# A change to a kernel

A Trainium2 kernel in Tile for eight cores. Each change is traced through the code before it is run; then its result is given, and at the end why.

## The inputs

From the reference program:

~~~python
kernel_name = 'mk_conv_seq_d2_conv_nchw256_8c8d96'
~~~

The reference program's inputs, by name, type and shape, before any split over the cores:

~~~text
x: bfloat16 [4, 256, 64, 64]
L0_conv_w1: bfloat16 [128, 256, 7, 7]
L0_conv_b1: bfloat16 [128]
L0_conv_w2: bfloat16 [49, 128, 1, 1]
L0_conv_b2: bfloat16 [49]
L1_conv_w1: bfloat16 [64, 256, 1, 1]
L1_conv_g1: bfloat16 [64]
L1_conv_b1: bfloat16 [64]
L1_conv_w2: bfloat16 [64, 64, 3, 3]
L1_conv_g2: bfloat16 [64]
L1_conv_b2: bfloat16 [64]
L1_conv_w3: bfloat16 [256, 64, 1, 1]
L1_conv_g3: bfloat16 [256]
L1_conv_b3: bfloat16 [256]
~~~

## The kernel

This version passes the check below. Parts that the changes do not touch are left out, as marked.

~~~python
from contextlib import ExitStack
import ml_dtypes
import numpy as np
from concourse import bass, mybir
from concourse.kernels.custom_comms.operand import get_peer_info
from concourse.libnrt import ArmIdentity
BF = mybir.dt.bfloat16
F32 = mybir.dt.float32
ALU = mybir.AluOpType
ACT = mybir.ActivationFunctionType
ET = mybir.EngineType
AX = mybir.AxisListType
EPS = 1e-5
PAIRS = [((1, 1), (1, 2)), ((2, 1), (2, 2)), ((1, 3), (2, 3)), ((3, 1), (3, 2)), ((3, 3),)]
NT = {1: 4, 2: 4, 3: 3}
BOTH, TOP, BOT = 0, 1, 2
PHASE = {
    (0, 0): [(0, BOTH), (1, BOTH)],
    (0, 1): [(0, BOT), (1, BOT), (2, BOTH)],
    (1, 0): [(1, BOTH), (3, BOTH)],
    (1, 1): [(1, BOT), (2, BOT), (3, BOT), (4, BOTH)],
}
def input_shard_spec():
    return {
        "x": (("core_a", "core_b"), None, None, None),
        "L0_conv_w1": (None, "hbm", None, None),
    }
def _consts():
    bf = ml_dtypes.bfloat16
    ident = np.eye(128, dtype=np.float32)
    zsel = np.zeros((128, 8, 15, 32), np.float32)
    for u in range(7):
# ... lines 33 to 43 left out
    for k in range(49):
        fold[k, BOTH, k] = fold[64 + k, BOTH, k] = 1
        fold[k, TOP, k] = 1
        fold[64 + k, BOT, k] = 1
    cb = np.concatenate([ident, mask.reshape(128, 32), fold.reshape(128, 147)], 1).astype(bf)
    f2 = np.tile(np.eye(64, dtype=np.float32), (2, 2))
    selp = np.zeros((128, 3), np.float32)
# ... lines 51 to 53 left out
    for p in range(2):
        for r in range(8):
            for slot in range(2):
# ... lines 57 to 59 left out
                sel3[p, 7 * r + 2 * t + 1 : 7 * r + 2 + 5 * t, 3 * slot + 2] = n
    cf = np.stack([np.concatenate([ident, f2, selp, sel3[p]], 1) for p in range(2)]).astype(np.float32)
    hm = np.ones((2, 128, 2), np.float32)
    hm[0, 64:, 0] = 0
    hm[1, :64, 1] = 0
    return cb, cf, zsel[:49].reshape(49, -1).astype(bf), hm
def kernel(tc, ins, outs):
# ... lines 67 to 76 left out
    half = pid % 2
    pp = es.enter_context(tc.sbuf_pool(name="persist", bufs=1))
    RN = [pp.tile([128, 3, 512 * n], BF, name=f"near{k}") for k, n in enumerate((1, 1, 2, 2, 2))]
    RF = [pp.tile([128, 4, 512], BF, name=f"far{k}") for k in range(8)]
    ev = [pp.tile([16 if i < 2 else 56, 128], F32, name=f"every{i}") for i in range(3)]
    W1 = pp.tile([128, 49, 64], BF, name="W1")
    EH = [pp.tile([128, 64], F32, name=f"eh{i}") for i in range(2)]
# ... lines 84 to 92 left out
    cb = pp.tile([128, 128 + 32 + 147], BF, name="cb")
    cf = pp.tile([128, 256 + 9], F32, name="cf")
    zs = pp.tile([49, 8, 15, 32], BF, name="zs")
    hmask = pp.tile([128, 2], F32, name="hmask_t")
    ident = cb[:, 0:128]
    mask = cb[:, 128:160].rearrange("p (a b) -> p a b", a=2)
    fold = cb[:, 160:307].rearrange("p (a b) -> p a b", a=3)
    identf, foldf, selp, sel3 = cf[:, 0:128], cf[:, 128:256], cf[:, 256:259], cf[:, 259:265]
    xT = pp.tile([128, 4, 6, 256], BF, name="xT")
    w2T = pp.tile([128, 64], BF, name="w2T")
    w2Tp = pp.tile([128, 128], BF, name="w2Tp")
    bcol = pp.tile([128, 1], F32, name="bcol")
    w1cT = pp.tile([128, 2, 64], BF, name="w1cT")
    w3T = pp.tile([128, 256], BF, name="w3T")
    dgG = pp.tile([128, 2, 128], BF, name="dgG")
    w3dz = pp.tile([128, 2, 2, 128], BF, name="w3dz")
    w3z = pp.tile([128, 2, 256], BF, name="w3z")
    WB = pp.tile([128, 2, 3, 128], BF, name="WB")
    gb = pp.tile([128, 8], F32, name="gb")
    wp = es.enter_context(tc.sbuf_pool(name="wpool", bufs=2))
    dp = es.enter_context(tc.sbuf_pool(name="dpool", bufs=1))
    ps = es.enter_context(tc.psum_pool(name="ps", bufs=1))
    psB = es.enter_context(tc.psum_pool(name="psB", bufs=3))
    wide = []
    fixed = {}
    def bank(name, dt=F32):
        if name in fixed:
            return ps.tile([128, 512], dt, name=name, tag=fixed[name])
        if wide:
            wide.append(0)
            i = len(wide) % 5
            if i < 2:
                return ps.tile([128, 512 if dt == F32 else 1024], dt, name=name, tag=f"acc{i}")
        return psB.tile([128, 512 if dt == F32 else 1024], dt, name=name, tag="b")
    acc = {}
    wz = pp.tile([128, 512], BF, name="wz")
    epst = pp.tile([128, 1], F32, name="epst")
    def warm(n):
        b = bank("warm")
        for _ in range(n):
            nc.tensor.matmul(b[:], wz[:, 0:128], wz[:], start=True, stop=True)
    early_cm = tc.sbuf_pool(name="early", bufs=1)
    ep = early_cm.__enter__()
    xr = [ep.tile([128, 48, 64], BF, name=f"xr{m}") for m in range(2)]
    ras = [
# ... lines 138 to 152 left out
    def block(slot):
        return bass.ds(128 - half * 128 if slot else half * 128, 128)
    def load_x(m):
        nc.sync.dma_start(
            out=xr[m][:, bass.ds(8 - 6 * half, 38), :],
            in_=x[0, block(m), bass.ds(half * 26, 38), :],
        )
    w1d = ins["L0_conv_w1"]
    w1t = ep.tile([128, 128, 49], BF, name="w1raw")
    def load_w1(c0, c1):
        nc.sync.dma_start(
            out=w1t[:, c0:c1].rearrange("o c t -> o (c t)"),
            in_=w1d[:, c0:c1].rearrange("o c u v -> o (c u v)"),
        )
    w2raw = ep.tile([49, 128], BF, name="w2raw")
    b1c = ep.tile([128, 1], BF, name="b1c")
    b2c = ep.tile([128, 1], BF, name="b2c")
# ... lines 170 to 180 left out
    w1c = ep.tile([64, 256], BF, name="w1c")
# ... lines 182 to 186 left out
    w2c = ep.tile([64, 64, 9], BF, name="w2c")
# ... lines 188 to 190 left out
    w3c = ep.tile([128, 2, 64], BF, name="w3c")
# ... lines 192 to 198 left out
    gbr = ep.tile([128, 8], BF, name="gbr")
    for i, nm in enumerate(("g1", "b1", "g2", "b2")):
        for h in range(2):
            nc.sync.dma_start(
                out=gbr[h * 64 : h * 64 + 64, i : i + 1],
                in_=ins["L1_conv_" + nm].rearrange("(o a) -> o a", a=1),
            )
    for i, nm in enumerate(("g3", "b3")):
        for m in range(2):
            nc.sync.dma_start(
# ... lines 209 to 211 left out
    dummy = ep.tile([128, 1], F32, name="dummy")
    nc.scalar.copy(dummy[:], epst[:])
    warm(9)
    pw = bank("pw2", BF)
    nc.tensor.transpose(pw[:, 0:49], w2raw[:, :], ident[0:49, 0:49])
    nc.vector.tensor_copy(w2T[:, 0:49], pw[:, 0:49])
    nc.vector.tensor_copy(w2Tp[:, 64:113], pw[:, 0:49])
    def make_bias():
        pb = bank("pbias")
        nc.tensor.matmul(pb[:, 0:1], w2Tp[:], b1c[:], start=True, stop=True)
        nc.vector.tensor_tensor(bcol[:], pb[:, 0:1], b2c[:], ALU.add)
    G = {}
    W = [wp.tile([128, 49, 64], BF, name="W0", bufs=1), W1]
    nc.gpsimd.memset(W[0][:, :, 49:64], 0.0)
    def fuse(groups):
        for g in groups:
            if g < 5:
                b = ps.tile([128, 512], F32, name="pfuse", tag=f"acc{g}")
            else:
                b = bank("pfuse")
            n = min(8, 49 - 8 * g)
            for t in range(n):
                nc.tensor.matmul(
                    b[:, t * 64 : t * 64 + 64], w1t[:, :, 8 * g + t], w2T[:], start=True, stop=True
                )
            dst = W[0][:, 8 * g : 8 * g + n, 0:49]
            nc.scalar.copy(dst, b[:, 0 : n * 64].rearrange("p (t k) -> p t k", k=64)[:, :, 0:49])
    def send_weights():
        for arm in tc.SwitchCoreId([ET.Pool], n=128):
            peer = by_logical[arm.logical ^ 1]
            info = get_peer_info(arm.pa, peer.pa)
            cc.remote_dma(
                W[1][:].rearrange("p t k -> p (t k)"),
                W[0][:].rearrange("p t k -> p (t k)"),
                remote_sem=sem_w,
                pid=info.peer_pid,
                routing_id=info.peer_routing_id,
                dma_engine_mask=info.peer_dma_mask,
            )
    GE = {}
    def fuse_sums(m, part):
        wv = W[m][:].rearrange("p (u v) k -> p u v k", u=7)
        add = nc.vector.tensor_tensor
        def pairsum(name, n, bufs=2):
            return wp.tile([128, n, 3, 64], BF, name=name, bufs=bufs)
        if part == -1:
            ge = pairsum("GE", 4, 1)
            GE[m] = ge
            add(ge[:, 0:4:2], wv[:, 0:7:4, 0:6:2], wv[:, 0:7:4, 1:6:2], ALU.add)
        elif part == 0:
            ge = GE[m]
            add(ge[:, 1:4:2], wv[:, 2:7:4, 0:6:2], wv[:, 2:7:4, 1:6:2], ALU.add)
            xs = wp.tile([128, 2, 7, 64], BF, name="XS")
            add(xs[:], wv[:, 0:7:4], wv[:, 2:7:4], ALU.add)
            gx = pairsum("GX", 2, 1)
            add(gx[:], xs[:, :, 0:6:2], xs[:, :, 1:6:2], ALU.add)
            G[m, 1] = [(wv[:, 0], ge[:, 0]), (wv[:, 4], ge[:, 2])], [(wv[:, 2], ge[:, 1]), (wv[:, 6], ge[:, 3])], [
                (xs[:, 0], gx[:, 0]),
                (xs[:, 1], gx[:, 1]),
            ]
        elif part == 1:
            us = wp.tile([128, 3, 7, 64], BF, name="US")
            add(us[:], wv[:, 0:6:2], wv[:, 1:6:2], ALU.add)
            gu = pairsum("GU", 3, 1)
            add(gu[:], us[:, :, 0:6:2], us[:, :, 1:6:2], ALU.add)
            lvl2(m, 2, 2, (1,))
            zs_ = wp.tile([128, 2, 7, 64], BF, name="ZS")
            add(zs_[:, 0], us[:, 0], us[:, 1], ALU.add)
            add(zs_[:, 1], us[:, 2], wv[:, 6], ALU.add)
            gz = pairsum("GZ", 2, 1)
            add(gz[:], zs_[:, :, 0:6:2], zs_[:, :, 1:6:2], ALU.add)
            G[m, 2] = [(us[:, 0], gu[:, 0]), (us[:, 2], gu[:, 2])], [(us[:, 1], gu[:, 1]), G[m, 1][1][1]], [
                (zs_[:, 0], gz[:, 0]),
                (zs_[:, 1], gz[:, 1]),
            ]
        else:
            x3 = wp.tile([128, 7, 64], BF, name="X3")
            add(x3[:], wv[:, 1], wv[:, 3], ALU.add)
            go = pairsum("GO", 3)
            add(go[:], wv[:, 1:7:2, 0:6:2], wv[:, 1:7:2, 1:6:2], ALU.add)
            g3 = pairsum("G3", 1)
            add(g3[:, 0], x3[:, 0:6:2], x3[:, 1:6:2], ALU.add)
            G[m, 3] = [(wv[:, 1], go[:, 0]), (wv[:, 5], go[:, 2])], [(wv[:, 3], go[:, 1])], [
                (x3, g3[:, 0]),
                (wv[:, 5], go[:, 2]),
            ]
    def weight(m, a, b, psi, n, mv):
        if psi >= 3:
            psi, n = ((0, 0), (1, 0), (0, 1))[n]
        row, g = G[m, a][psi][n]
        if b == 2:
            return row[:, 6] if mv == 3 else g[:, mv]
        return row[:, 2 * mv + (b == 3)]
    D = {}
    OB = {1: 6, 2: 6, 3: 5}
    def blocks(t, a):
        ob = OB[a]
        return t[:, 0 : 11 if a < 3 else 10], t[:, 0:5], t[:, 1 : ob], t[:, ob : ob + 5]
    def dtag(m, a, b):
        if 3 not in (a, b):
            return f"D{a}{b}"
        if a == 3 and b < 3:
            return f"D{1 + m}{b}"
        return f"D{min(a, 2) if b == 3 and a < 3 else a}3_{m}"
    def rows(m, a):
        xm = xr[m][:, 2:46].rearrange("p (i f) w -> p i f w", f=4)
        t = ras[m][a - 1]
        for par in range(2):
            o = par * OB[a]
            n = 5 if par or a == 3 else 6
            dst = t[:, o : o + n, :, 6:70]
            lo = slice(par, par + 2 * n - 1, 2)
            hi = slice(par + 1, par + 2 * n, 2)
            if a == 1:
                nc.vector.tensor_tensor(dst, xm[:, lo, 0:2, :], xm[:, lo, 2:4, :], ALU.subtract)
            elif a == 2:
                nc.scalar.copy(dst, xm[:, lo, 2:4, :])
            else:
                nc.vector.tensor_tensor(dst, xm[:, hi, 0:2, :], xm[:, lo, 2:4, :], ALU.subtract)
    def cols(m, a, b, eng=None):
        eng = eng or nc.vector
        d = dp.tile([128, 11, 4, 19], BF, name=f"D{a}{b}", tag=dtag(m, a, b) + ("x" if (m, a, b) == (1, 2, 1) else ""))
        n = 11 if a < 3 else 10
        src = ras[m][a - 1][:, 0:n].rearrange("p i h w -> p (i h) w").rearrange("p g (j f) -> p g f j", f=4)
        dst = d[:, 0:n].rearrange("p i (h w) j -> p (i h) w j", h=2)
        def tap(off, cnt=19):
            return src[:, :, off % 4 : off % 4 + 2, off // 4 : off // 4 + cnt]
        if b == 1:
            eng.tensor_tensor(dst, tap(0), tap(2), ALU.subtract)
        else:
            nc.gpsimd.memset(d[:, :, :, 18:19], 0.0)
            eng.tensor_tensor(dst[:, :, :, 0:18], tap(4, 18), tap(2, 18), ALU.subtract)
        D[m, a, b] = d
    def lvl2(m, a, b, which=(0, 1), eng=None):
        eng = eng or nc.vector
        src = ras[m][a - 1] if b == 2 else D[m, a, b][:]
        v = src.rearrange("p i c j -> p i (c j)")
        ob = OB[a]
        n3 = ob - 1
        w = 152 if b == 2 else 76
        for psi in which:
            n = n3 if psi else 5
            d = dp.tile([128, 5, w], BF, name=f"E{a}{b}{psi}", tag=f"E{psi}" + dtag(m, a, b))
            eng.tensor_tensor(d[:, 0:n], v[:, psi : psi + n], v[:, ob : ob + n], ALU.subtract)
            D[m, a, b, psi] = d
# ... lines 357 to 371 left out
    def make_xT(m):
        xv = xr[m].rearrange("p (r h) (w f) -> p h f r w", h=2, f=2)
        for c in range(4):
            if m == 0 and c == 3:
                b = ps.tile([128, 1024], BF, name="pxT", tag="acc2")
            else:
                b = bank("pxT", BF)
            for k in range(6):
                for q in range(4):
                    nc.tensor.transpose(
                        b[32 * q : 32 * q + 32, k * 128 : k * 128 + 128], xv[:, c // 2, c % 2, 4 * k + q, :], ident
                    )
            dst = xT[:, c, :, m * 128 : m * 128 + 128]
            src = b[:, 0:768].rearrange("p (k c) -> p k c", k=6)
            if (m and c % 2) or c == 3:
                nc.vector.tensor_copy(dst, src)
            else:
                nc.scalar.copy(dst, src)
    TAG13 = ("acc0", "acc2", "acc3", "acc0", "acc2")
    SLOT2 = (("a", 0), ("a", 1), ("b", 0), ("c", 0))
    TAG2 = {"a": "acc1", "b": "acc4", "c": "acc1"}
    acc2 = {}
    NH = {1: (2, 2, 2), 2: (2, 2, 2), 3: (2, 1, 2)}
    def accv(k, h, b, psi):
        if psi == 2:
            g, half2 = SLOT2[k]
            v = acc2[g][h * 64 : h * 64 + 64, 256 * half2 : 256 * half2 + 256]
        else:
            v = acc[k][h * 64 : h * 64 + 64, :].rearrange("p (k s x) -> p k s x", k=4, s=2)[:, :, psi % 3]
            if b == 2:
                return v.rearrange("p k (h f j) -> p k h f j", h=2, f=2)
            return v.rearrange("p k (c j) -> p k c j", c=4)
        if b == 2:
            return v.rearrange("p (g f j) -> p g f j", f=2, j=16)
        return v.rearrange("p (k c j) -> p k c j", c=4, j=16)
    started = set()
    def conv(m, k, lo=0, hi=None):
        if k not in acc:
            acc[k] = ps.tile([128, 512], F32, name=f"acc{k}", tag=TAG13[k])
            if k < 4 and SLOT2[k][0] not in acc2:
                g = SLOT2[k][0]
                acc2[g] = ps.tile([128, 512], F32, name=f"accP{k}", tag=TAG2[g])
        taps = [
            [(p, psi, n, mv) for psi in range(3) for n in range(NH[p[0]][psi]) for mv in range(NT[p[1]])]
            for p in PAIRS[k]
        ]
        if len(taps) == 2:
            seq = [(h, *t) for both in zip(*taps) for h, t in enumerate(both)]
        else:
            seq = [
                (i % 2, (3, 3), 3 + so, mu, mv)
                for i, (so, mu, mv) in enumerate((so, mu, mv) for so in range(2) for mu in range(3) for mv in range(3))
            ]
        for i, (h, (a, b), psi, n, mv) in enumerate(seq):
            if not lo <= i < (len(seq) if hi is None else hi):
                continue
            key = (h, SLOT2[k][0] if psi == 2 else k)
            dst = accv(k, h, b, psi)
            mov = moving(m, a, b, psi, n, mv)
            if b == 2 and psi != 2:
                mov = mov.rearrange("p (k h) f j -> p k h f j", h=2)
            nc.tensor.matmul(
                dst,
                weight(m, a, b, psi, n, mv),
                mov,
                start=key not in started,
                stop=m == 1,
                skip_group_check=True,
            )
            started.add(key)
    w3d = ep.tile([128, 2, 2, 64], BF, name="w3d")
    def prep():
        w2d = ep.tile([64, 9, 2, 64], BF, name="w2d")
        for h in range(2):
            nc.scalar.copy(w3d[:, :, h, :], w3c[:])
        for h in range(2):
            nc.scalar.copy(w2d[:, :, h, :], w2c[:].rearrange("o i t -> o t i"))
        pw1 = bank("pw1c", BF)
        for m in range(2):
            nc.tensor.transpose(
                pw1[:, m * 64 : m * 64 + 64], w1c[:, m * 128 : m * 128 + 128], ident[0:64, 0:64]
            )
        nc.scalar.copy(w1cT[:].rearrange("p m o -> p (m o)"), pw1[:, 0:128])
        pw2 = bank("pw2c", BF)
        for t in range(9):
            nc.tensor.transpose(
                pw2[:, t * 64 : t * 64 + 64], w2d[:, t].rearrange("o h i -> o (h i)"), ident[0:64, 0:64]
            )
        tv = pw2[:, 0:576].rearrange("p (y x o) -> p y x o", y=3, x=3)
        nc.scalar.copy(WB[0:64, 0, :, 0:64], tv[0:64, 1])
        nc.scalar.copy(WB[0:64, 0, :, 64:128], tv[0:64, 0])
        nc.scalar.copy(WB[0:64, 1, :, 64:128], tv[0:64, 2])
        nc.scalar.copy(WB[64:128, 0, :, 0:64], tv[64:128, 0])
        nc.scalar.copy(WB[64:128, 1, :, 0:64], tv[64:128, 2])
        nc.scalar.copy(WB[64:128, 1, :, 64:128], tv[64:128, 1])
    def prep3():
        pw3 = bank("pw3c", BF)
        for m in range(2):
            nc.tensor.transpose(
                pw3[:, m * 128 : m * 128 + 128], w3d[:, m].rearrange("o h c -> o (h c)"), ident
            )
        nc.scalar.copy(w3T[:], pw3[:, 0:256])
    P = {}
    def evacP(k):
        p = RN[k][:, 2, :] if k < 2 else lp.tile([128, 512], BF, name=f"P{k}")[:]
        if k == 4:
            nc.scalar.copy(p, acc[k][:])
            P[k] = p
            return
        p2 = dp.tile([128, 256], F32, name="pair2", bufs=2)
        g, half2 = SLOT2[k]
        src = acc2[g][:, 256 * half2 : 256 * half2 + 256]
        if k == 1:
            nc.scalar.activation(p2[:], src, ACT.Identity, bias=bcol[:])
        else:
            nc.scalar.copy(p2[:], src)
        nc.vector.tensor_tensor(
            p.rearrange("p (k s x) -> p k s x", k=4, s=2),
            acc[k][:].rearrange("p (k s x) -> p k s x", k=4, s=2),
            p2[:].rearrange("p (k x) -> p k x", k=4).unsqueeze(2).to_broadcast([128, 4, 2, 64]),
            ALU.add,
        )
        P[k] = p
    rows(0, 1)
    rows(0, 2)
    cols(0, 2, 1, nc.gpsimd)
    lvl2(0, 2, 2, (0,), nc.gpsimd)
    nc.gpsimd.memset(WB[:], 0.0)
    nc.gpsimd.memset(w3dz[:], 0.0)
    nc.gpsimd.memset(w3z[:], 0.0)
    cols(0, 1, 1)
    lvl2(0, 1, 1)
    lvl2(0, 1, 2)
    cols(0, 1, 3, nc.gpsimd)
    fixed["warm"] = "acc4"
    warm(3)
    make_xT(0)
    warm(4)
    fixed.clear()
    lvl2(0, 2, 1)
    fuse((0, 3, 4, 1, 5, 6, 2))
    send_weights()
    fuse_sums(0, -1)
    rows(1, 1)
    fuse_sums(0, 0)
    conv(0, 0)
    fuse_sums(0, 1)
    rows(1, 2)
    prep()
    make_bias()
    conv(0, 1)
    cols(1, 1, 1)
    cols(1, 2, 1, nc.gpsimd)
    lvl2(1, 1, 1)
    lvl2(1, 1, 2)
    lvl2(1, 2, 2, (0,), nc.gpsimd)
    cc.wait_inc(sem_w, 16, acquire=[W1[:]])
    fuse_sums(1, -1)
    fuse_sums(1, 0)
    conv(1, 0)
    prep3()
    lvl2(1, 2, 1)
    fuse_sums(1, 1)
    lvl2(0, 1, 3, (0, 1), nc.gpsimd)
    cols(0, 2, 3, nc.gpsimd)
    cols(1, 1, 3, nc.gpsimd)
    cols(1, 2, 3, nc.gpsimd)
    conv(1, 1)
    rows(0, 3)
    rows(1, 3)
    fuse_sums(0, 2)
    lvl2(0, 2, 3)
    evacP(0)
    evacP(1)
    make_xT(1)
    lvl2(1, 1, 3)
    lvl2(1, 2, 3)
    for h in range(2):
        nc.gpsimd.tensor_copy(w3dz[:, :, h, 64 * h : 64 * h + 64], w3c[:])
    nc.gpsimd.tensor_copy(gb[:], gbr[:])
    early_cm.__exit__(None, None, None)
    lp = es.enter_context(tc.sbuf_pool(name="late", bufs=1, reuse_waits="tile"))
    spare = [RF[6][:, 0:2], RF[6][:, 2:4], RF[7][:, 0:2], RF[7][:, 2:4], RN[0][:, 0:2], RN[1][:, 0:2]]
    spare = [
        t.rearrange("p a b -> p (a b)").rearrange("p (r t c w) -> p r t c w", r=2, t=4, c=4) for t in spare
    ]
    A = [spare[0:3], spare[3:6]]
    Y = lp.tile([128, 2, 32, 64], BF, name="Y")
    S = lp.tile([128, 17, 66], BF, name="S")
    AT = {}
    SM = {}
    def phaseL(fh, fw):
        L = bank("L")
        lst = PHASE[fh, fw]
        for t in range(4):
            for i, (k, f) in enumerate(lst):
                nc.tensor.matmul(
                    L[:, t * 49 : t * 49 + 49],
                    P[k][:, t * 128 : t * 128 + 128],
# ... lines 571 to 576 left out
        mx = lp.tile([128, 4], F32, name="mx", bufs=2)
        nc.vector.tensor_reduce(mx[:], Lv, axis=AX.X, op=ALU.max, negate=True)
        e = lp.tile([128, 4, 49], F32, name="e", bufs=2)
        sm = lp.tile([128, 4], F32, name="sm", bufs=2)
        for t in range(4):
            nc.scalar.activation(
                e[:, t], Lv[:, t], ACT.Exp, bias=mx[:, t : t + 1], accum_out=sm[:, t : t + 1]
            )
        SM[fh, fw] = (e, sm)
    def phaseN(fh, fw):
        e, sm = SM[fh, fw]
        nc.vector.reciprocal(sm[:], sm[:])
        at = lp.tile([128, 4, 49], BF, name="at", bufs=3)
        nc.vector.tensor_tensor(at[:], e[:], sm[:].unsqueeze(2).to_broadcast([128, 4, 49]), ALU.mult)
        AT[fh, fw] = at
    def phaseT(fh, fw):
        at = AT[fh, fw]
        pt = bank("pat", BF)
        for t in range(4):
            nc.tensor.transpose(pt[0:49, t * 128 : t * 128 + 128], at[:, t, :], ident)
        aT = lp.tile([49, 8, 4, 16], BF, name="aT", bufs=2)
        nc.scalar.copy(aT[:].rearrange("p a b c -> p (a b c)"), pt[0:49, 0:512])
        AT[fh, fw] = aT
    def phaseG(fh, fw, bs=(1, 0, 2)):
        aT = AT[fh, fw]
        for b in bs:
            rhs_ok = [rh for rh in range(2) if (2 * rh + fh, b) not in ((0, 2), (3, 0))]
            G = bank("G")
            Gv = G[:].rearrange("p (r t c j s) -> p r t c j s", r=2, t=4, c=4, j=4)
            av = aT[:].rearrange("p (t r) c (j s) -> p r t c s j", r=2, s=4)
            for rh in rhs_ok:
                r = 2 * rh + fh
                for s4 in range(4):
                    s = 2 * s4 + fw
                    ri = 4 * (b - 1) - r + 7
                    nc.tensor.matmul(
                        Gv[:, rh, :, :, :, s4],
                        zs[0:49, s, ri : ri + 4, :].rearrange("p a b -> p (a b)"),
# ... lines 615 to 621 left out
            nc.vector.tensor_tensor(
                A[fh][b][:, r0:r1].rearrange("p r t c (w f) -> p f (r t c) w", f=2)[:, fw],
                G[:, r0 * 256 : r1 * 256].rearrange("p (g w) -> p g w", w=16),
                mask[:, fw].unsqueeze(1).to_broadcast([128, n, 16]),
                ALU.mult,
            )
    def conv1(dst, hp, row, i0, n, p0, first):
        for m in range(2):
            nc.tensor.matmul(
                dst[hp * 64 : hp * 64 + 64, p0 * 64 : (p0 + n) * 64],
                w1cT[:, m, :],
                Y[:, m].rearrange("p (i f) w -> p i f w", f=4)[:, i0 : i0 + n, row, :],
                start=(m == 0 and first),
                stop=(m == 1),
                skip_group_check=True,
            )
    npy = [0]
    def involute(fh, parts=((0, 0, 0), (1, 0, 1), (0, 1, 0), (1, 1, 1))):
        for m, tp, on_act in parts:
            if True:
                b = ps.tile([128, 512], F32, name="py", tag=("acc4", "acc2", "acc3")[npy[0] % 3])
# ... lines 643 to 645 left out
                for db in (1, 0, 2):
                    for t2 in range(2):
                        t = tp * 2 + t2
                        for c in range(4):
                            rs = slice(0, 2)
                            if (fh, db) == (0, 2):
                                rs = slice(1, 2)
                            if (fh, db) == (1, 0):
                                rs = slice(0, 1)
                            nc.tensor.matmul(
                                bv[:, t2, c // 2, c % 2, rs, :],
                                xT[:, c, t + db, m * 128 : m * 128 + 128],
# ... lines 658 to 664 left out
                    :, 4 * tp : 4 * tp + 4, 128 * fh : 128 * fh + 128
                ]
                src = b[:].rearrange("p (g w) -> p g w", g=4)
                if on_act == 2:
                    nc.scalar.copy(dst[:, 0:2], src[:, 0:2])
                    nc.vector.tensor_copy(dst[:, 2:4], src[:, 2:4])
                elif not on_act:
                    nc.vector.tensor_copy(dst, src)
                else:
                    nc.scalar.copy(dst, src)
    cols(0, 3, 1, nc.gpsimd)
    cols(1, 3, 1, nc.gpsimd)
    cols(0, 3, 3, nc.gpsimd)
    cols(1, 3, 3, nc.gpsimd)
    for h in range(2):
        nc.gpsimd.tensor_copy(w3z[64 * h : 64 * h + 64, h, :], w3T[64 * h : 64 * h + 64, :])
    for m in range(2):
        nc.gpsimd.tensor_scalar(dgG[:, m], ident, gb[:, 4 + m : 5 + m], None, ALU.mult)
    nc.gpsimd.memset(S[:, :, 0:1], 0.0)
    nc.gpsimd.memset(S[:, :, 65:66], 0.0)
    conv(0, 2, 0, 24)
    phaseL(0, 0)
    lvl2(0, 3, 2)
    conv(0, 2, 24)
    phaseN(0, 0)
    lvl2(0, 3, 1)
    fuse_sums(1, 2)
    conv(1, 2)
    evacP(2)
    lvl2(1, 3, 2)
    lvl2(1, 3, 1)
    conv(0, 3, 0, 16)
    phaseT(0, 0)
# ... lines 698 to 728 left out
    involute(0, ((1, 1, 1),))
    wide.clear()
    involute(1, ((0, 0, 0), (1, 0, 1), (0, 1, 0), (1, 1, 2)))
    HX = [ps.tile([128, 512], F32, name="HX0", tag="acc0"), psB.tile([128, 512], F32, name="HX1", tag="b")]
    HZ = [ps.tile([128, 512], F32, name="HZ0", tag="acc1"), psB.tile([128, 512], F32, name="HZ1", tag="b")]
    fixed.update(warm="acc3", prow0="acc4", pg0="acc2")
    conv1(HZ[0], 0, 0, 1, 4, 0, True)
    conv1(HX[0], 1, 1, 0, 4, 0, True)
    bs0 = lp.tile([128, 4, 6], F32, name="bs0")
    conv1(HX[0], 0, 2, 0, 4, 0, True)
    conv1(HZ[0], 1, 3, 0, 4, 0, True)
    conv1(HZ[1], 0, 0, 5, 3, 0, True)
    conv1(HZ[1], 0, 0, 0, 1, 3, False)
    conv1(HX[1], 1, 1, 4, 4, 0, True)
    nc.vector.bn_stats(bs0[:, 0], HX[0][:, 0:256])
    nc.vector.bn_stats(bs0[:, 1], HZ[0][:, 0:256])
    conv1(HX[1], 0, 2, 4, 4, 0, True)
    conv1(HZ[1], 1, 3, 4, 4, 0, True)
    edge = lp.tile([128, 64], F32, name="edge")
    nc.vector.bn_stats(bs0[:, 2], HX[1][:, 0:256])
    nc.scalar.copy(edge[:], HZ[1][:, 192:256])
    nc.vector.bn_stats(bs0[:, 3], HZ[1][:, 0:256])
    ms.__exit__(None, None, None)
    pe_only = es.enter_context(ExitStack())
    pe_only.enter_context(tc.manual_schedule(engines={ET.PE, ET.DVE, ET.Activation}))
    def small(n, cols, name):
        return lp.tile([n, cols], F32, name=name)
    def stats_exchange(i, st, ncol, fold_m):
        pr = bank(f"prow{i}")
        nc.tensor.matmul(pr[0:ncol, 0:128], st[:, 0:ncol], fold_m, start=True, stop=True)
        row = small(ncol, 128, f"row{i}")
        nc.vector.tensor_copy(row[:], pr[0:ncol, 0:128])
        inc = cc.remote_dma_broadcast_einops(
            ev[i][:], row[:], remote_sem=sem_st[i], repeat="R s f -> S (R s) f"
        )
        return inc
    def bn_local(i, tiles):
        bs = lp.tile([128, len(tiles), 6], F32, name=f"bs{i}")
        for j, t in enumerate(tiles):
            nc.vector.bn_stats(bs[:, j], t)
        return bn_finish(i, bs)
    def bn_finish(i, bs):
        st = small(128, 2, f"st{i}")
        nc.vector.bn_aggr(st[:], bs[:].rearrange("p a b -> p (a b)"))
        nc.vector.scalar_tensor_tensor(st[:, 1:2], st[:, 0:1], st[:, 0:1], st[:, 1:2], ALU.mult, ALU.add)
        return st
    def bn_affine(i):
        pg = bank(f"pg{i}")
        nc.tensor.matmul(pg[:, 0:3], ev[i][:], selp[0:16, :], start=True, stop=True)
        v = small(128, 1, f"v{i}")
        sc = small(128, 1, f"sc{i}")
        bi = small(128, 1, f"bi{i}")
        nc.vector.tensor_scalar(v[:], pg[:, 1:2], pg[:, 0:1], pg[:, 2:3], ALU.mult, ALU.add)
        nc.scalar.activation(v[:], v[:], ACT.Abs_reciprocal_sqrt, bias=epst[:])
        nmg = small(128, 1, f"nmg{i}")
        nc.vector.tensor_tensor(nmg[:], pg[:, 1:2], gb[:, 2 * i : 2 * i + 1], ALU.mult)
        nc.vector.scalar_tensor_tensor(bi[:], nmg[:], v[:], gb[:, 2 * i + 1 : 2 * i + 2], ALU.mult, ALU.add)
        nc.vector.tensor_tensor(sc[:], v[:], gb[:, 2 * i : 2 * i + 1], ALU.mult)
        return sc, bi
    for arm in tc.SwitchCoreId([ET.Pool], n=128):
        peer = by_logical[arm.logical ^ 1]
        info = get_peer_info(arm.pa, peer.pa)
        for n in range(2):
            hp = slice(64 * n, 64 * n + 64)
            cc.remote_dma(
                EH[1 - n][hp],
                edge[hp],
                remote_sem=sem_halo,
                pid=info.peer_pid,
                routing_id=info.peer_routing_id,
                dma_engine_mask=info.peer_dma_mask,
            )
    for n in range(2):
        hp = slice(64 * n, 64 * n + 64)
        nc.gpsimd.tensor_copy(EH[n][hp], edge[hp])
    st = bn_finish(0, bs0)
    warm(6)
    inc0 = stats_exchange(0, st, 2, foldf)
    warm(5)
    cc.wait_inc(sem_st[0], inc0, acquire=[ev[0][:]])
    cc.wait_inc(sem_halo, 32, acquire=[e[:] for e in EH])
    sc, bi = bn_affine(0)
    warm(4)
    xv = [t[:, 0:256].rearrange("p (i w) -> p i w", i=4) for t in HX]
    zv = [t[:, 0:256].rearrange("p (i w) -> p i w", i=4) for t in HZ]
    def act_aff(dst, src):
        nc.scalar.activation(dst, src, ACT.Relu, bias=bi[:], scale=sc[:])
    zg = [(S[:, 2:5:2, 1:65], zv[0][:, 0:2]), (S[:, 6:9:2, 1:65], zv[0][:, 2:4]), (S[:, 10:15:2, 1:65], zv[1][:, 0:3])]
    def aff(g):
        nc.vector.tensor_scalar(*zg[g], sc[:], bi[:], ALU.mult, ALU.add)
    def clip(g):
        nc.vector.tensor_scalar(zg[g][0], zg[g][0], 0.0, None, ALU.max)
    def edge_row(n, eng, step):
        row = S[:, 16 * n, 1:65]
        if step == 0:
            eng.tensor_scalar(row, EH[n][:], sc[:], bi[:], ALU.mult, ALU.add)
        else:
            eng.tensor_scalar(row, row, 0.0, hmask[:, n : n + 1], ALU.max, ALU.mult)
    edge_row(1, nc.gpsimd, 0)
    edge_row(1, nc.gpsimd, 1)
    aff(0)
    edge_row(0, nc.vector, 0)
    clip(0)
    edge_row(0, nc.vector, 1)
    aff(1)
    clip(1)
    act_aff(S[:, 1:4:2, 1:65], xv[0][:, 0:2])
    act_aff(S[:, 5:8:2, 1:65], xv[0][:, 2:4])
    act_aff(S[:, 9:16:2, 1:65], xv[1])
    act_aff(*zg[2])
    fixed.clear()
    c2t = [ps.tile([128, 512], F32, name=f"C2_{n}", tag=f"acc{2 + n}") for n in range(3)]
    for n in range(4):
        c2 = c2t[0][:, 256 * n : 256 * n + 256] if n < 2 else c2t[n - 1][:, 0:256]
        for i in range(6):
            bl, dx = i // 3, i % 3
            nc.tensor.matmul(
                c2,
                WB[:, bl, dx, :],
                S[:, 4 * n + bl : 4 * n + bl + 4, dx : dx + 64],
                start=(i == 0),
                stop=(i == 5),
            )
    C2 = [c2t[0][:], c2t[1][:, 0:256], c2t[2][:, 0:256]]
    warm(4)
    bs1 = lp.tile([128, 3, 6], F32, name="bs1")
    for j, t in enumerate(C2):
        nc.vector.bn_stats(bs1[:, j], t)
    st = small(128, 2, "st1")
    nc.vector.bn_aggr(st[:], bs1[:].rearrange("p a b -> p (a b)"))
    nc.vector.scalar_tensor_tensor(st[:, 1:2], st[:, 0:1], st[:, 0:1], st[:, 1:2], ALU.mult, ALU.add)
    inc1 = stats_exchange(1, st, 2, foldf)
    warm(5)
    cc.wait_inc(sem_st[1], inc1, acquire=[ev[1][:]])
    sc, bi = bn_affine(1)
    warm(6)
    hs = small(128, 4, "hs")
    h2 = [lp.tile([128, 512 if q == 0 else 256], BF, name=f"H2_{q}") for q in range(3)]
    tmp = [lp.tile([128, 256], BF, name=f"h2tmp{q}") for q in range(2)]
    for q in range(2):
        c = slice(256 * q, 256 * q + 256)
        nc.scalar.activation(
            h2[0][:, c], C2[0][:, c], ACT.Relu, bias=bi[:], scale=sc[:], accum_out=hs[:, q : q + 1]
        )
    for q in range(2):
        nc.vector.tensor_scalar(tmp[q][:], C2[q + 1], sc[:], bi[:], ALU.mult, ALU.add)
    for q in range(2):
        nc.vector.tensor_scalar(h2[q + 1][:], tmp[q][:], 0.0, 0.0, ALU.max, ALU.add, accum_out=hs[:, q + 2 : q + 3])
    H2 = [h2[0][:, 0:256], h2[0][:, 256:512], h2[1][:], h2[2][:]]
    cnt = [0]
    slots = [("acc1", ps), ("acc0", ps), ("b", psB), ("b", psB), ("b", psB), ("acc2", ps), ("acc3", ps), ("acc4", ps)]
    def conv3(m, q, tag=None):
        tg, pool = slots[cnt[0] % 8]
        cnt[0] += 1
        t = pool.tile([128, 512], F32, name="c3", tag=tg)
        for par in range(2):
            nc.tensor.matmul(
                t[:].rearrange("p (j r w) -> p r j w", r=2, w=64)[:, par],
                w3z[:, par, m * 128 : m * 128 + 128],
                H2[q],
                start=(par == 0),
                stop=True,
                skip_group_check=True,
            )
        return t
    bs3 = lp.tile([128, 4, 6], F32, name="bs3")
    st3 = small(128, 7, "st3")
    hsb = lp.tile([128, 2, 4], BF, name="hsb")
    nc.gpsimd.tensor_copy(hsb[:, 0], hs[:])
    nc.gpsimd.tensor_tensor(hsb[:, 1], hs[:], hsb[:, 0], ALU.subtract)
    for n, q in enumerate(range(4)):
        t = conv3(0, q)
        nc.vector.bn_stats(bs3[:, q], t[:])
        t = conv3(1, q)
        junk = lp.tile([128, 512], BF, name="junk", bufs=2)
        nc.scalar.activation(junk[:], t[:], ACT.Square, accum_out=st3[:, 3 + q : 4 + q])
    pm = bank("pm")
    for i in range(8):
        nc.tensor.matmul(
            pm[:, 0:1], w3T[:, 128:256], hsb[:, i // 4, i % 4 : i % 4 + 1], start=(i == 0), stop=(i == 7)
        )
    warm(2)
    nc.scalar.copy(st3[:, 2:3], pm[:, 0:1])
    nc.vector.bn_aggr(st3[:, 0:2], bs3[:].rearrange("p a b -> p (a b)"))
    nc.vector.scalar_tensor_tensor(
        st3[:, 1:2], st3[:, 0:1], st3[:, 0:1], st3[:, 1:2], ALU.mult, ALU.add
    )
    FT = {}
    def preload(k):
        m, q = k // 4, k % 4
        FT[k] = (
            ps.tile([128, 512], F32, name=f"FT{k}", tag=f"acc{k}")
            if k < 5
            else psB.tile([128, 512], F32, name=f"FT{k}", tag="b")
        )
        nc.tensor.matmul(
            FT[k][:],
            ident,
            Y[:, m, 8 * q : 8 * q + 8, :].rearrange("p h w -> p (h w)"),
            start=True,
            stop=False,
            skip_group_check=True,
        )
    pe_only.close()
    fs = es.enter_context(ExitStack())
    fs.enter_context(tc.manual_schedule(engines={ET.PE, ET.DVE, ET.Activation}))
    def c3mm(k, lhs=None, first=False):
        lhs = w3s[k // 4][:] if lhs is None else lhs
        for par in range(2):
            nc.tensor.matmul(
                FT[k][:].rearrange("p (j r w) -> p r j w", r=2, w=64)[:, par],
                lhs[:, par],
                H2[k % 4],
                start=(first and par == 0),
                stop=True,
                skip_group_check=True,
            )
    FT[0] = ps.tile([128, 512], F32, name="FT0", tag="acc0")
    c3mm(0, w3z[:, :, 0:128], True)
    preload(1)
    inc2 = stats_exchange(2, st3, 7, identf)
    for k in range(2, 5):
        preload(k)
    warm(1)
    cc.wait_inc(sem_st[2], inc2, acquire=[ev[2][:]])
    pg = bank("pg3")
    nc.tensor.matmul(pg[:, 0:6], ev[2][:], sel3[0:56, :], start=True, stop=True)
    warm(4)
    sc3 = small(128, 2, "sc3")
    bi3 = small(128, 2, "bi3")
    v3 = small(128, 2, "v3")
    dg = lp.tile([128, 2, 128], BF, name="dg")
    w3s = [lp.tile([128, 2, 128], BF, name=f"w3s{m}") for m in range(2)]
    NG = [(0, 1), (1, 1), (2, 2), (4, 2), (6, 2)]
    FG = [lp.tile([128, 512 * n], BF, name=f"F{k}") for k, n in NG]
    F = [FG[0], FG[1]] + [FG[2 + i // 2][:, 512 * (i % 2) : 512 * (i % 2) + 512] for i in range(6)]
    pw3s = bank("pw3s")
    def w3scale_a(m):
        for par in range(2):
            nc.tensor.matmul(
                pw3s[:, par * 128 : par * 128 + 128],
                w3dz[:, m, par],
                dg[:, m],
                start=True,
                stop=True,
                skip_group_check=True,
            )
    def w3scale_b(m):
        nc.scalar.copy(w3s[m][:].rearrange("p a b -> p (a b)"), pw3s[:, 0:256])
    def make_sc(m):
        c = slice(m, m + 1)
        nc.vector.tensor_tensor(sc3[:, c], v3[:, c], gb[:, 4 + m : 5 + m], ALU.mult)
    def make_bi(m):
        c = slice(m, m + 1)
        nc.vector.scalar_tensor_tensor(bi3[:, c], nmg3[:, c], v3[:, c], gb[:, 6 + m : 7 + m], ALU.mult, ALU.add)
    def relu(k, on_act):
        m = k // 4
        if on_act:
            nc.scalar.activation(F[k][:], FT[k][:], ACT.Relu, bias=bi3[:, m : m + 1])
        else:
            nc.vector.tensor_scalar(F[k][:], FT[k][:], bi3[:, m : m + 1], 0.0, ALU.add, ALU.max)
    def make_v(m):
        g = [pg[:, 3 * m + i : 3 * m + i + 1] for i in range(3)]
        nc.vector.tensor_scalar(v3[:, m : m + 1], g[1], g[0], g[2], ALU.mult, ALU.add)
    def make_rs(m):
        nc.scalar.activation(v3[:, m : m + 1], v3[:, m : m + 1], ACT.Abs_reciprocal_sqrt, bias=epst[:])
    ftmp = lp.tile([128, 256], F32, name="ftmp")
    nmg3 = small(128, 2, "nmg3")
    def make_nmg(m):
        nc.vector.tensor_tensor(nmg3[:, m : m + 1], pg[:, 3 * m + 1 : 3 * m + 2], gb[:, 4 + m : 5 + m], ALU.mult)
    make_v(0)
    make_rs(0)
# ... lines 1001 to 1004 left out
    def f0(h):
        c = slice(256 * h, 256 * h + 256)
        nc.vector.scalar_tensor_tensor(
            ftmp[:], FT[0][:, c], sc3[:, 0:1], Y[:, 0, 4 * h : 4 * h + 4, :].rearrange("p h w -> p (h w)"), ALU.mult, ALU.add
        )
        nc.vector.tensor_scalar(F[0][:, c], ftmp[:], bi3[:, 0:1], 0.0, ALU.add, ALU.max)
    nc.scalar.activation(dg[:, 0], dgG[:, 0], ACT.Identity, scale=v3[:, 0:1])
    f0(0)
    w3scale_a(0)
    make_rs(1)
    nc.vector.tensor_scalar(dg[:, 1], dgG[:, 1], v3[:, 1:2], None, ALU.mult)
    w3scale_b(0)
    f0(1)
# ... lines 1018 to 1039 left out
    NEAR, FAR = (1, 5, 4), (2, 6, 3, 7)
    parts = [[(0, 256), (256, 512)]] + [[(0, 512)]] * 7
    def dst(r, k, n, b=1):
        m, q = k // 4, k % 4
        c = (m + r) % 2
        h = 32 * (r % 2) + 8 * q
        o = out[r // 2 : r // 2 + 2 * b - 1 : 2, 128 * c : 128 * c + 128, h : h + 8 * n, :]
        return o.rearrange("b c h w -> c b (h w)")
    for arm in tc.SwitchCoreId([ET.Pool, ET.SP], n=128):
        r = arm.logical % 8
        if r == 0:
            def engines(ranks):
                return sum(
                    bin(get_peer_info(by_logical[arm.logical + i].pa, arm.pa).peer_dma_mask).count("1")
                    for i in ranks
                )
            def near(g):
                k, n = NG[g]
                cc.wait_inc(sem_n[g], engines(NEAR) * sum(len(parts[i]) for i in range(k, k + n)), acquire=[RN[g][:]])
                nc.sync.dma_start(out=dst(1, k, n, 2), in_=RN[g][:, 0:2, :])
                nc.sync.dma_start(out=dst(4, k, n), in_=RN[g][:, 2:3, :])
            def far(k):
                cc.wait_inc(sem_f[k], engines(FAR) * len(parts[k]), acquire=[RF[k][:]])
                nc.sync.dma_start(out=dst(2, k, 1, 2), in_=RF[k][:, 0:2, :])
                nc.sync.dma_start(out=dst(3, k, 1, 2), in_=RF[k][:, 2:4, :])
# ... lines 1065 to 1076 left out
        else:
            peer = by_logical[arm.logical - r]
            info = get_peer_info(arm.pa, peer.pa)
            for k in range(8):
                if r in NEAR:
                    g = max(i for i in range(5) if NG[i][0] <= k)
                    o = 512 * (k - NG[g][0])
                    to, sem = RN[g][:, NEAR.index(r), o : o + 512], sem_n[g]
# ... lines 1085 to 1097 left out
~~~

## The check

Each version is built for the chip and then run in the instruction-level simulator with its race detector on. The run must end, and the outputs must be finite and agree with the reference within bounds. A version can fail by a data race, a semaphore race, a deadlock, NaN or inf, wrong values, a read of memory that it has not written, or a refusal by the build. The simulator fills memory that was never written with NaN and refuses most reads of bytes that still belong to an earlier tile. Tile gives a tile its slot at its first write; tiles of one tag take their slots in the order in which the code first writes them, while other ready work may be reordered; a deadlock over slots is found when the kernel is built. The race detector takes semaphore waits and drains, with what follows from them, as order. Queue order serves between TensorE's matmuls and transposes, except in the row-tile case below; on another engine it does not order a compute instruction's write after an earlier compute instruction's read, whatever the distance. It also counts as data races, when nothing orders them, two engines on one PSUM bank and 32-partition quadrant, reads included; two matmuls from different row tiles of one tiling mode into one bank and quadrant; and two Pool instructions in which different Q7 cores both read or both write the same 16 partitions, the cores being counted from each operand's start partition. A wait on an engine's compute instruction covers its earlier compute instructions. Most reads of SBUF or PSUM bytes last written under another tensor's name are refused, padding included.

## Change 1, to the kernel above

~~~diff
--- before.py
+++ after.py
@@ -439,9 +439,9 @@
                 skip_group_check=True,
             )
             started.add(key)
-    w3d = ep.tile([128, 2, 2, 64], BF, name="w3d")
+    w3d = pp.tile([128, 2, 2, 64], BF, name="w3d")
+    w2d = pp.tile([64, 9, 2, 64], BF, name="w2d")
     def prep():
-        w2d = ep.tile([64, 9, 2, 64], BF, name="w2d")
         for h in range(2):
             nc.scalar.copy(w3d[:, :, h, :], w3c[:])
         for h in range(2):
@@ -452,10 +452,15 @@
                 pw1[:, m * 64 : m * 64 + 64], w1c[:, m * 128 : m * 128 + 128], ident[0:64, 0:64]
             )
         nc.scalar.copy(w1cT[:].rearrange("p m o -> p (m o)"), pw1[:, 0:128])
-        pw2 = bank("pw2c", BF)
+    def prep2():
+        pw2 = ps.tile([128, 1024], BF, name="pw2c", tag="acc2")
         for t in range(9):
             nc.tensor.transpose(
                 pw2[:, t * 64 : t * 64 + 64], w2d[:, t].rearrange("o h i -> o (h i)"), ident[0:64, 0:64]
+            )
+        for m in range(2):
+            nc.tensor.transpose(
+                pw2[:, 576 + m * 128 : 704 + m * 128], w3d[:, m].rearrange("o h c -> o (h c)"), ident
             )
         tv = pw2[:, 0:576].rearrange("p (y x o) -> p y x o", y=3, x=3)
         nc.scalar.copy(WB[0:64, 0, :, 0:64], tv[0:64, 1])
@@ -464,13 +469,7 @@
         nc.scalar.copy(WB[64:128, 0, :, 0:64], tv[64:128, 0])
         nc.scalar.copy(WB[64:128, 1, :, 0:64], tv[64:128, 2])
         nc.scalar.copy(WB[64:128, 1, :, 64:128], tv[64:128, 1])
-    def prep3():
-        pw3 = bank("pw3c", BF)
-        for m in range(2):
-            nc.tensor.transpose(
-                pw3[:, m * 128 : m * 128 + 128], w3d[:, m].rearrange("o h c -> o (h c)"), ident
-            )
-        nc.scalar.copy(w3T[:], pw3[:, 0:256])
+        nc.scalar.copy(w3T[:], pw2[:, 576:832])
     P = {}
     def evacP(k):
         p = RN[k][:, 2, :] if k < 2 else lp.tile([128, 512], BF, name=f"P{k}")[:]
@@ -496,13 +495,9 @@
     rows(0, 2)
     cols(0, 2, 1, nc.gpsimd)
     lvl2(0, 2, 2, (0,), nc.gpsimd)
-    nc.gpsimd.memset(WB[:], 0.0)
-    nc.gpsimd.memset(w3dz[:], 0.0)
-    nc.gpsimd.memset(w3z[:], 0.0)
     cols(0, 1, 1)
     lvl2(0, 1, 1)
     lvl2(0, 1, 2)
-    cols(0, 1, 3, nc.gpsimd)
     fixed["warm"] = "acc4"
     warm(3)
     make_xT(0)
@@ -521,15 +516,15 @@
     make_bias()
     conv(0, 1)
     cols(1, 1, 1)
+    lvl2(1, 1, 2, (0, 1), nc.gpsimd)
     cols(1, 2, 1, nc.gpsimd)
     lvl2(1, 1, 1)
-    lvl2(1, 1, 2)
     lvl2(1, 2, 2, (0,), nc.gpsimd)
+    cols(0, 1, 3, nc.gpsimd)
     cc.wait_inc(sem_w, 16, acquire=[W1[:]])
     fuse_sums(1, -1)
     fuse_sums(1, 0)
     conv(1, 0)
-    prep3()
     lvl2(1, 2, 1)
     fuse_sums(1, 1)
     lvl2(0, 1, 3, (0, 1), nc.gpsimd)
@@ -546,6 +541,9 @@
     make_xT(1)
     lvl2(1, 1, 3)
     lvl2(1, 2, 3)
+    nc.gpsimd.memset(WB[:], 0.0)
+    nc.gpsimd.memset(w3dz[:], 0.0)
+    nc.gpsimd.memset(w3z[:], 0.0)
     for h in range(2):
         nc.gpsimd.tensor_copy(w3dz[:, :, h, 64 * h : 64 * h + 64], w3c[:])
     nc.gpsimd.tensor_copy(gb[:], gbr[:])
@@ -676,8 +674,6 @@
     cols(1, 3, 1, nc.gpsimd)
     cols(0, 3, 3, nc.gpsimd)
     cols(1, 3, 3, nc.gpsimd)
-    for h in range(2):
-        nc.gpsimd.tensor_copy(w3z[64 * h : 64 * h + 64, h, :], w3T[64 * h : 64 * h + 64, :])
     for m in range(2):
         nc.gpsimd.tensor_scalar(dgG[:, m], ident, gb[:, 4 + m : 5 + m], None, ALU.mult)
     nc.gpsimd.memset(S[:, :, 0:1], 0.0)
@@ -747,6 +743,7 @@
     edge = lp.tile([128, 64], F32, name="edge")
     nc.vector.bn_stats(bs0[:, 2], HX[1][:, 0:256])
     nc.scalar.copy(edge[:], HZ[1][:, 192:256])
+    prep2()
     nc.vector.bn_stats(bs0[:, 3], HZ[1][:, 0:256])
     ms.__exit__(None, None, None)
     pe_only = es.enter_context(ExitStack())
@@ -802,9 +799,11 @@
         hp = slice(64 * n, 64 * n + 64)
         nc.gpsimd.tensor_copy(EH[n][hp], edge[hp])
     st = bn_finish(0, bs0)
-    warm(6)
+    warm(4)
     inc0 = stats_exchange(0, st, 2, foldf)
     warm(5)
+    for h in range(2):
+        nc.gpsimd.tensor_copy(w3z[64 * h : 64 * h + 64, h, :], w3T[64 * h : 64 * h + 64, :])
     cc.wait_inc(sem_st[0], inc0, acquire=[ev[0][:]])
     cc.wait_inc(sem_halo, 32, acquire=[e[:] for e in EH])
     sc, bi = bn_affine(0)
@@ -813,7 +812,7 @@
     zv = [t[:, 0:256].rearrange("p (i w) -> p i w", i=4) for t in HZ]
     def act_aff(dst, src):
         nc.scalar.activation(dst, src, ACT.Relu, bias=bi[:], scale=sc[:])
-    zg = [(S[:, 2:5:2, 1:65], zv[0][:, 0:2]), (S[:, 6:9:2, 1:65], zv[0][:, 2:4]), (S[:, 10:15:2, 1:65], zv[1][:, 0:3])]
+    zg = [(S[:, 4:9:2, 1:65], zv[0][:, 1:4]), (S[:, 2:3, 1:65], zv[0][:, 0:1]), (S[:, 10:15:2, 1:65], zv[1][:, 0:3])]
     def aff(g):
         nc.vector.tensor_scalar(*zg[g], sc[:], bi[:], ALU.mult, ALU.add)
     def clip(g):
@@ -829,31 +828,30 @@
     aff(0)
     edge_row(0, nc.vector, 0)
     clip(0)
+    aff(1)
     edge_row(0, nc.vector, 1)
-    aff(1)
     clip(1)
-    act_aff(S[:, 1:4:2, 1:65], xv[0][:, 0:2])
     act_aff(S[:, 5:8:2, 1:65], xv[0][:, 2:4])
     act_aff(S[:, 9:16:2, 1:65], xv[1])
     act_aff(*zg[2])
-    fixed.clear()
-    c2t = [ps.tile([128, 512], F32, name=f"C2_{n}", tag=f"acc{2 + n}") for n in range(3)]
-    for n in range(4):
-        c2 = c2t[0][:, 256 * n : 256 * n + 256] if n < 2 else c2t[n - 1][:, 0:256]
+    act_aff(S[:, 1:4:2, 1:65], xv[0][:, 0:2])
+    C2 = {}
+    for n in (1, 2, 3, 0):
+        c2 = ps.tile([128, 512], F32, name=f"C2_{n}", tag=f"acc{(0, 2, 3, 4)[n]}")
+        C2[n] = c2[:, 0:256]
         for i in range(6):
             bl, dx = i // 3, i % 3
             nc.tensor.matmul(
-                c2,
+                C2[n],
                 WB[:, bl, dx, :],
                 S[:, 4 * n + bl : 4 * n + bl + 4, dx : dx + 64],
                 start=(i == 0),
                 stop=(i == 5),
             )
-    C2 = [c2t[0][:], c2t[1][:, 0:256], c2t[2][:, 0:256]]
     warm(4)
-    bs1 = lp.tile([128, 3, 6], F32, name="bs1")
-    for j, t in enumerate(C2):
-        nc.vector.bn_stats(bs1[:, j], t)
+    bs1 = lp.tile([128, 4, 6], F32, name="bs1")
+    for j in (1, 2, 3, 0):
+        nc.vector.bn_stats(bs1[:, j], C2[j])
     st = small(128, 2, "st1")
     nc.vector.bn_aggr(st[:], bs1[:].rearrange("p a b -> p (a b)"))
     nc.vector.scalar_tensor_tensor(st[:, 1:2], st[:, 0:1], st[:, 0:1], st[:, 1:2], ALU.mult, ALU.add)
@@ -863,20 +861,16 @@
     sc, bi = bn_affine(1)
     warm(6)
     hs = small(128, 4, "hs")
-    h2 = [lp.tile([128, 512 if q == 0 else 256], BF, name=f"H2_{q}") for q in range(3)]
-    tmp = [lp.tile([128, 256], BF, name=f"h2tmp{q}") for q in range(2)]
-    for q in range(2):
-        c = slice(256 * q, 256 * q + 256)
-        nc.scalar.activation(
-            h2[0][:, c], C2[0][:, c], ACT.Relu, bias=bi[:], scale=sc[:], accum_out=hs[:, q : q + 1]
-        )
-    for q in range(2):
-        nc.vector.tensor_scalar(tmp[q][:], C2[q + 1], sc[:], bi[:], ALU.mult, ALU.add)
-    for q in range(2):
-        nc.vector.tensor_scalar(h2[q + 1][:], tmp[q][:], 0.0, 0.0, ALU.max, ALU.add, accum_out=hs[:, q + 2 : q + 3])
-    H2 = [h2[0][:, 0:256], h2[0][:, 256:512], h2[1][:], h2[2][:]]
+    H2 = [lp.tile([128, 256], BF, name=f"H2_{q}") for q in range(4)]
+    tmp = {q: lp.tile([128, 256], BF, name=f"h2tmp{q}") for q in (3, 0)}
+    for q in (1, 2):
+        nc.scalar.activation(H2[q][:], C2[q], ACT.Relu, bias=bi[:], scale=sc[:], accum_out=hs[:, q : q + 1])
+    for q in (3, 0):
+        nc.vector.tensor_scalar(tmp[q][:], C2[q], sc[:], bi[:], ALU.mult, ALU.add)
+    for q in (3, 0):
+        nc.vector.tensor_scalar(H2[q][:], tmp[q][:], 0.0, 0.0, ALU.max, ALU.add, accum_out=hs[:, q : q + 1])
     cnt = [0]
-    slots = [("acc1", ps), ("acc0", ps), ("b", psB), ("b", psB), ("b", psB), ("acc2", ps), ("acc3", ps), ("acc4", ps)]
+    slots = [("acc1", ps), ("b", psB), ("b", psB), ("b", psB), ("acc2", ps), ("acc3", ps), ("acc4", ps), ("acc0", ps)]
     def conv3(m, q, tag=None):
         tg, pool = slots[cnt[0] % 8]
         cnt[0] += 1
@@ -885,7 +879,7 @@
             nc.tensor.matmul(
                 t[:].rearrange("p (j r w) -> p r j w", r=2, w=64)[:, par],
                 w3z[:, par, m * 128 : m * 128 + 128],
-                H2[q],
+                H2[q][:],
                 start=(par == 0),
                 stop=True,
                 skip_group_check=True,
@@ -896,7 +890,7 @@
     hsb = lp.tile([128, 2, 4], BF, name="hsb")
     nc.gpsimd.tensor_copy(hsb[:, 0], hs[:])
     nc.gpsimd.tensor_tensor(hsb[:, 1], hs[:], hsb[:, 0], ALU.subtract)
-    for n, q in enumerate(range(4)):
+    for n, q in enumerate((1, 2, 3, 0)):
         t = conv3(0, q)
         nc.vector.bn_stats(bs3[:, q], t[:])
         t = conv3(1, q)
@@ -938,7 +932,7 @@
             nc.tensor.matmul(
                 FT[k][:].rearrange("p (j r w) -> p r j w", r=2, w=64)[:, par],
                 lhs[:, par],
-                H2[k % 4],
+                H2[k % 4][:],
                 start=(first and par == 0),
                 stop=True,
                 skip_group_check=True,
~~~

### Trace

**Step 1. Inventory, in diff order.**
- `w3d` and `w2d` move from `ep` to `pp`: 512 B and 2304 B per partition become persistent.
- `prep` loses the nine `w2d` transposes. The new `prep2` does them in `pw2` (pool `ps`, tag `acc2`) with the two `w3d` transposes at columns 576 to 831. `prep3` goes.
- The memsets of `WB`, `w3dz`, `w3z` move late, and `cols(0, 1, 3)` moves behind `lvl2(1, 2, 2)`.
- `lvl2(1, 1, 2)` moves to Pool, before `cols(1, 2, 1)`.
- The `w3z` copies from `w3T` move behind `warm(5)` of exchange 0.
- `prep2()` is called before the last `bn_stats` of `bs0`.
- `warm(6)` becomes `warm(4)`.
- `zg[0]` and `zg[1]` are regrouped, and the `act_aff` calls reordered.
- `fixed.clear()` goes. C2 becomes four tiles, written in the order 1, 2, 3, 0, on tags acc2, acc3, acc4, acc0.
- `bs1` takes four rows; `H2` becomes four tiles; `slots` is rotated; `conv3` runs in the order 1, 2, 3, 0.

**Step 2. `w2d` and `w3d` across the end of `early`.** Could `prep2` read freed bytes? It runs after `early_cm.__exit__`. Its inputs are `w2d[:, t]`, `w3d[:, m]` and `ident` (a slice of `cb`). All three are in `pp`, and `prep` writes the first two under the same names. `w3c` and `w2c` remain in `ep` and are read only by `prep` and by the `w3dz` copies, both before the exit. The change to `pp.tile` closes this. The space total cannot be formed from the printed lines; the growth is about 2.8 KiB persistent.

**Step 3. `pw2` in one bank.** The tile is 1024 BF elements, 2048 B, which is one bank. The first transposes fill 0 to 575; the others fill 576 to 703 and 704 to 831. Do the nine 64-partition transposes disturb the last two? The Trainium skill's PSUM page says a 2-byte transpose writes aligned pairs, clears bits rather than data, and never accumulates. Each run starts even and has an even length, so the data stands. `w2d` rows: `[64, 9, 2, 64]` transposes to 128 × 64, and ACT's copies from `tv` go half by half, 0:64 from 0:64. Legal.

**Step 4. The `acc2` slot around `pw2`.** The latest earlier `acc2` tiles are the `py` tiles of `involute`, whose evacuations are partly left out but precede in the code. The next one is `pg0`, through `fixed["pg0"] = "acc2"`. `pw2` has only ACT readers, which depend on nothing later than the transposes. `pg0` is then read by DVE in `bn_affine(0)`, and C2_1 follows. No cycle here.

**Step 5. Late memsets and the `w3z` copies.** `WB` and `w3z` are zeroed on Pool in the list before the early exit. `prep2` writes `WB` blocks afterwards on ACT, and the `w3z` copies come after `w3T` is written by `nc.scalar.copy(w3T[:], pw2[:, 576:832])`. Tile tracks the accesses, so zero then fill is ordered. `w3z` is first read by `conv3`, later. `w3T` is next read by `pm`, later too.

**Step 6. Pool moves.** `lvl2(1, 1, 2)` with b == 2 reads `ras[1][0]`, written by `rows(1, 1)` earlier. Its tag is `E…D12`, last held by the tiles of (0, 1, 2), which belong to PAIRS[0] and are read by `conv(0, 0)`, earlier in the code. The new tile is read by `conv(1, 0)`, later. `cols(0, 1, 3)` reads `ras[0][0]` and is used by `lvl2(0, 1, 3)`, which still follows. Its tag is `D13_0`, separate from m = 1. These close on the order of calls.

**Step 7. S rows.** `zv[0]` holds rows 2, 4, 6, 8. `zg[0]` is `S[:, 4:9:2]`, rows 4, 6, 8, from `zv[0][:, 1:4]`, three on each side. `zg[1]` is row 2 from index 0. `zg[2]` is rows 10, 12, 14. ACT writes 1, 3, then 5, 7, then 9 to 15 odd; the edges give 0 and 16. Every row 0 to 16 is covered, and C2_1 needs rows 4 to 8, C2_0 rows 0 to 4.

**Step 8. C2 slots and `warm`.** The tag expression `(0, 2, 3, 4)[n]` gives C2_1 on acc2, C2_2 on acc3, C2_3 on acc4 and C2_0 on acc0. The predecessors free up: acc2 held `pg0`; acc4 held `prow0`; acc0 held HX0, whose last reader is the last `act_aff`. acc3 held the earlier `warm` tiles.

What does `warm(4)` right after the loop use? `fixed.update(warm="acc3", prow0="acc4", pg0="acc2")` was the last change to `fixed`, and the `fixed.clear()` that followed it is deleted. `bank("warm")` therefore takes `if name in fixed` and returns a `ps` tile with tag `acc3`. Pool `ps` has `bufs=1`. The slot is held by C2_2.

**Step 9. When C2_2 is released.** Its readers are `bn_stats(bs1[:, 2], C2[2])` and `nc.scalar.activation(H2[2][:], C2[2], …, bias=bi[:], scale=sc[:], …)` for q = 2. The second needs `sc, bi = bn_affine(1)`. That needs `pg1`, a PE matmul on `ev[1]`, after `cc.wait_inc(sem_st[1], inc1, …)`. That in turn needs `stats_exchange(1)`, whose `prow1` matmul is on PE. Both matmuls come after `warm(4)` in the code.

**Step 10. Can PE step past the warm matmul?** This stretch lies inside `tc.manual_schedule(engines={ET.PE, ET.DVE, ET.Activation})`, entered before and closed by `pe_only.close()` only after the `preload` definition. PE is named there, so its written order is kept. The warm's first write waits for C2_2's release; the release waits for ACT; ACT waits for `pg1`; `pg1` stands behind the warm on PE. The cycle is closed.

In the old version the clear sent this warm to `psB`'s `b` slots, which frees the order; there C2_1 also sat on acc3, so the clear was what kept them apart.

A question remains: could the warm tile be given its slot some other way? A tile gets its slot at its first write, and tag `acc3` has just the one. No other.

**Step 11. Remaining places.** `prow1` and `pg1` are not keys in `fixed` and go to `psB`. The later `warm(5)` and `warm(6)` also use `acc3`, and `warm(5)` meets the same obstacle. `conv3` runs its eight tiles over eight distinct slots: acc1, three `b`, acc2, acc3, acc4, acc0. C2_0 on acc0 is read by DVE's `tmp[0]` before that. `bs1` and `hs` columns are each written once, and their order does not change sums materially.

**Step 12. Weighing.** The moved reads, the packed `pw2` bank and the S regrouping hold on the printed lines. The one certain fault is the stale `warm="acc3"` meeting C2_2 on the same single slot, with C2_2's last reader downstream of the PE work behind that warm. It does not depend on timing, and the scheduler meets it while the kernel is built, before any simulated value matters. The forecast is a deadlock over the `acc3` slot.

Verdict before the run: it deadlocks (chance of passing: 4 in 100).

### Result

The version deadlocked.

~~~text
concourse.bass_interp.DeadlockException: Deadlock detected!
Tile warm_2052 (needed by I-2053, InstMatmult from kernel.py::133) is waiting for a slot of tag 'acc3' of pool 'ps' (bufs=1); all of that tag's slots are held by C2_2_2031.
If the tiles on a line above must be live at the same time, raise bufs= for their tag or give some of them another tag.
Core 0, ins I-2054, InstMatmult from kernel.py::133 deadlocked waiting for instruction I-2053, InstMatmult from kernel.py::133 to start in instruction I-2054
Core 0, ins I-2055, InstMatmult from kernel.py::133 deadlocked waiting for instruction I-2054, InstMatmult from kernel.py::133 to start in instruction I-2055
Core 0, ins I-2066, InstMatmult from kernel.py::755 deadlocked waiting for instruction I-2056, InstMatmult from kernel.py::133 to start in instruction I-2066
Core 0, ins I-2068, InstTensorCopy from kernel.py::757 deadlocked waiting for instruction I-2066, InstMatmult from kernel.py::755 to complete in instruction I-2068
Core 0, ins I-2069, InstRemoteDMABroadcastHostgenTriggerAnt from kernel.py::758 deadlocked waiting for instruction I-2068, InstTensorCopy from kernel.py::757 to complete in instruction I-2069
Core 0, ins I-2071, InstMatmult from kernel.py::133 deadlocked waiting for instruction I-2066, InstMatmult from kernel.py::755 to start in instruction I-2071
Core 0, ins I-2072, InstMatmult from kernel.py::133 deadlocked waiting for instruction I
~~~

## Trying a fix

Step 8 found it, with steps 9 and 10. `warm_2052` is the `warm(4)` tile after the C2 loop and `C2_2_2031` holds `acc3`; I-2066 is `prow1`'s matmul, stuck behind it on PE. The deleted `fixed.clear()` must return before the loop; it also frees `warm(5)` and `warm(6)`.

~~~diff
--- before.py
+++ after.py
@@ -836,4 +836,5 @@
     act_aff(*zg[2])
     act_aff(S[:, 1:4:2, 1:65], xv[0][:, 0:2])
+    fixed.clear()
     C2 = {}
     for n in (1, 2, 3, 0):
~~~

With `fixed` empty and `wide` cleared, every later `warm` takes one of three `b` slots. HX1 and HZ1 leave theirs after `act_aff` calls that the C2 matmuls need anyway, so no cycle returns. The rotated `conv3` slots free through reads placed earlier in the code. What remains open is whatever the deadlock hid: a race around the late Pool copies into `w3z`, or `pw2` on `acc2`. Both look ordered, so a pass is likely. Chance of passing: 87 in 100.

The patched version passed the check.

The pass confirms that nothing else in the change fails the check; the patched version was not run on a chip. The patch cures the fault for the check and gives up only the deleted clear. "The deleted `fixed.clear()` must return before the loop" is too strong: placed after the loop but ahead of `warm(4)` it would do as well, since no C2 tile reads `fixed`.

## Why change 1 failed

The deciding rule is that the one slot of a `ps` tag is held until its tile's last access, for C2_2 its last reader. It comes from `bufs=1` in the code and from the message. Before the change `fixed.clear()` stood ahead of the C2 tiles and sent the next `warm` tile to `psB`'s `b` slots, so the C2_1 tile, which was then on `acc3`, could wait for `bn_affine(1)` safely.

On a chip. The build stops while the instructions are being ordered, so no program exists and nothing reaches a chip.

The trace in hindsight. One detail is false: step 7 gives ACT's writes in the old order. After the change ACT writes rows 5 and 7 first, then the odd rows 9 to 15, then `zg[2]`, and rows 1 and 3 last. Every row is still covered, so that step's conclusion stands. Steps 8 to 10 decided it. The message confirms the slot and PE's kept order, while the reader of C2_2 comes from the code, since the printed part of the message does not name it. Step 11's remark that the later `warm(5)` would meet the same obstacle is not shown by the message. Step 2 left the space total open and step 4 rested partly on the left-out lines of `involute`. The patched version keeps the moved tiles, `prep2` and the new C2 order and passes, so those doubts are closed as far as the check goes.

To carry over. When a change removes a reset of a name-to-tag table or renames tiles onto those tags, list every later call that still uses an entry. Then check whether the slot's last reader depends on work queued behind that call on an engine whose order is kept.
